# A change to a kernel

A Trainium2 kernel in raw Bass. Each change is traced through the code before it is run; then its result is given, and at the end why.

## The inputs

From the reference program:

~~~python
kernel_name = 'mk_decoder_preln_d1_seqx_r4_9a8624'
~~~

The reference program's inputs, by name, type and shape:

~~~text
x: float32 [8, 512, 256]
ctx_1024: float32 [8, 64, 256]
itok_BxS_8_8191: int32 [8, 512]
itok_BxS2_1_8191: int32 [8, 64]
mask_BxSxS2_if1: int32 [8, 512, 64]
L0_attn_Wq: float32 [256, 256]
L0_attn_Wk: float32 [256, 256]
L0_attn_Wv: float32 [256, 256]
L0_attn_Wf: float32 [256, 256]
L0_attn_g_norm_w: float32 [64]
L0_attn_Wo: float32 [256, 256]
L0_xattn_W_q: float32 [256, 256]
L0_xattn_W_k: float32 [256, 256]
L0_xattn_W_v: float32 [256, 256]
L0_xattn_W_o: float32 [256, 256]
L0_ffn_Wr: float32 [256, 8]
L0_ffn_W1: float32 [8, 256, 1024]
L0_ffn_W3: float32 [8, 256, 1024]
L0_ffn_W2: float32 [8, 1024, 256]
~~~

## The kernel

This version passes the check below. Parts that the changes do not touch are left out, as marked.

~~~python
from contextlib import ExitStack
import concourse.bass as bass
import numpy as np
from concourse import mybir
ALU = mybir.AluOpType
ACT = mybir.ActivationFunctionType
AX = mybir.AxisListType
F32 = mybir.dt.float32
I32 = mybir.dt.int32
U32 = mybir.dt.uint32
F32R = mybir.dt.float32r
BF16 = mybir.dt.bfloat16
P = 128
# ... lines 14 to 21 left out
XH, XD, KL = 16, 16, 64
# ... lines 23 to 27 left out
E, F, TOPK = 8, 1024, 2
# ... lines 29 to 32 left out
GPE = CAP // GS
NG = E * GPE
# ... lines 35 to 51 left out
def decoder_layer(nc, x, qpos, kpos, mask, ctx_t, wq, wk, wv, wf, gnorm, wo,
# ... lines 53 to 57 left out
    with ctx:
# ... lines 59 to 89 left out
        before = part1("before", [P, P], BF16)
# ... lines 91 to 112 left out
        xin = part1("xin", [P, 4, D])
# ... lines 114 to 122 left out
        up, down = part1("up", [P, 2, D]), part1("down", [P, D])
# ... lines 124 to 143 left out
        mask_i = part1("mask_i", [P, 2, KL], I32)
# ... lines 145 to 203 left out
        x_landed = [sem(f"x_landed{i}") for i in range(4)]
        mask_landed = [sem(f"mask_landed{i}") for i in range(2)]
# ... lines 206 to 213 left out
        logits_mm, lg_ok, lgm_ok, lgd_ok, be_ok, bsum_ok, floor_ok, bp_ok, p_mm, p_ok, mix_mm, mix_ok = sems(
            "logits_mm lg_ok lgm_ok lgd_ok be_ok bsum_ok floor_ok bp_ok p_mm p_ok mix_mm mix_ok")
        read_mm, sq_ok, bss_ok, ms_ok, bw_ok, bo_ok, o_mm, o_ok, y_mm, x1_ok = sems(
            "read_mm sq_ok bss_ok ms_ok bw_ok bo_ok o_mm o_ok y_mm x1_ok")
        send_step = sem("send_step")
        x_stats, x_vared, x_rstded, x_normed, x_cols_mm, x_cols_ok, xq_mm, xq_ok = sems(
            "x_stats x_vared x_rstded x_normed x_cols_mm x_cols_ok xq_mm xq_ok")
        kbd_ok, vbd_ok, hid_ok, query_rows_ok, xs_mm, sc_ok, scm_ok, ex_ok = sems(
            "kbd_ok vbd_ok hid_ok query_rows_ok xs_mm sc_ok scm_ok ex_ok")
        et_mm, et_ok, av_mm, xln_ok, xrec_ok, xot_ok, xy_mm, x2_ok = sems(
            "et_mm et_ok av_mm xln_ok xrec_ok xot_ok xy_mm x2_ok")
        r_stats, r_vared, r_rstded, r_normed, r_cols_mm, r_cols_ok, rlg_mm, rlg_ok = sems(
            "r_stats r_vared r_rstded r_normed r_cols_mm r_cols_ok rlg_mm rlg_ok")
        topi_ok, both_ok, gap_ok, re_ok, cnt_mm, place_ok, taken_ok, slots_ok, route_step, halves_zeroed = sems(
            "topi_ok both_ok gap_ok re_ok cnt_mm place_ok taken_ok slots_ok route_step halves_zeroed")
        down_ok, decay_ok, kt_ok, both_g_ok = sems("down_ok decay_ok kt_ok both_g_ok")
        left = dict(f_cols=f_cols_ok, qk=qk_ok, vf=g_ok, gates=gates_ok, decay_cols=h_ok, ks_cols=ks_ok, sums=z_ok,
                    scores0=a_ok, scores1=a_ok, logits=lg_ok, p_cols=p_ok, mix0=mix_ok, mix1=mix_ok, read=bo_ok, o_cols=o_ok, y=x1_ok,
                    x_cols=query_rows_ok, xq=xq_ok, x_scores0=sc_ok, x_scores1=sc_ok, e_cols0=et_ok, e_cols1=et_ok,
                    values=xot_ok, xy=x2_ok, r_cols=r_cols_ok, r_logits=rlg_ok, counts=taken_ok)
        sent = [sem(f"sent{i}") for i in range(4)]
        raw_landed = [sem(f"raw_landed{m}") for m in range(3)]
        w_hi_ok, w_lo_ok, xe_hi_ok, h_hi_ok, h_lo_ok = sems("w_hi_ok w_lo_ok xe_hi_ok h_hi_ok h_lo_ok")
        xe_landed = sem("xe_landed")
        xet_mm, xet_ok, up_mm, silu_ok, gated_ok, dn_mm, y_ok = sems("xet_mm xet_ok up_mm silu_ok gated_ok dn_mm y_ok")
        added, held, turned = sem("added"), sem("held"), sem("turned")
        about_landed, blocks_landed = ([sem(f"{t}{i}") for i in range(2)] for t in ("about_landed", "blocks_landed"))
        x2_stored = [sem(f"x2_stored{i}") for i in range(2)]
        spare_stored = sem("spare_stored")
        def over_chunks(step, behind=None):
            def at(b, c):
                def run(lag, work):
                    n = b * CPB + c - lag
                    if 0 <= n < NCH:
                        work(n, (c - lag) % CPB, b + (c - lag) // CPB)
                return run
            for s in range(NCH):
                step(at(s // CPB, s % CPB))
            for c in range(LAGS):
                step(at(B, c))
                if behind is not None:
                    behind(c)
        def bank_left(pe, name, n):
            turn = next(t for t in turns if name in [x for x, _ in t])
            i = [x for x, _ in turn].index(name)
            lag = turn[i][1]
            for j, (other, other_lag) in enumerate(turn):
                m = n + lag - other_lag - (1 if j >= i else 0)
                if isinstance(n, int):
                    m = min(m, NCH - 1)
                    if m >= 0:
                        pe.wait_ge(left[other], m + 1)
                elif j == (i - 1) % len(turn):
                    pe.wait_ge(left[other], m + 1)
        def over_groups(eng, step):
            for j in range(GPL):
                step(0, j)
            with eng.Fori(1, E // 2 - 1) as d:
                for j in range(GPL):
                    step(d, j)
            for j in range(GPL):
                step(E // 2 - 1, j)
        def splits(d, j, f):
            e, g = 2 * d + j // GPE, j % GPE
            if g in (1, 2, 3) and f in (3, 6) and not is_last(e, E - 1):
                return e + 1, (g - 1) * 2 + (f == 6)
            return None
        def later(n, k):
            return not isinstance(n, int) or n >= k
        def is_last(n, last):
            return isinstance(n, int) and n == last
        CONSTS = 11 + XH
        W_LOADS = 7 + B
        CHUNK_CONSTS = 10
        x_rows = x.rearrange("b (c p) d -> (b c p) d", p=P)
        mask_rows = mask.rearrange("b t k -> (b t) k")
        block = ctx.enter_context(nc.Block())
        @block.sync
        def _(sp):
            def feat(w):
# ... lines 294 to 299 stand in the diff
            sp.dma_start(ctx_s[:, :, :], feat(ctx_t)).then_inc(ctx_landed, 16)
            for j, w in ((1, xwk_t), (2, xwv_t)):
                sp.dma_start(xw[:, j, :, :], feat(w)).then_inc(ctx_landed, 16)
            sp.dma_start(wo_raw[:, :, :], feat(wo)).then_inc(w_landed, 16)
            gcol = gnorm.rearrange("(m a) -> m a", a=1)
            sp.dma_start(gn[0:M, :], gcol).then_inc(w_landed, 16)
            sp.dma_start(gn[M:2 * M, :], gcol).then_inc(w_landed, 16)
            for j, w in ((0, xwq_t), (3, xwo_t)):
                sp.dma_start(xw[:, j, :, :], feat(w)).then_inc(w_landed, 16)
            sp.dma_start(wr_s[:, :, :], feat(wr)).then_inc(w_landed, 16)
# ... lines 310 to 315 stand in the diff
                    sp.dma_start(out[SPARE:SPARE + P, :], empty[:, 0:D]).then_inc(spare_stored, 16)
                rows = xe_dram[j * SLOTS // 4:(j + 1) * SLOTS // 4, :].rearrange("(r p) d -> p r d", p=P)
                sp.dma_start(rows, empty[:, :].rearrange("p (r d) -> p r d", r=1).to_broadcast([P, SLOTS // P // 4, ROW]))\
                  .then_inc(zeros_sent, 16)
            def load_expert(e):
                for m, (w, tiles) in enumerate(((w1, KT), (w3, KT), (w2, FT))):
                    sp.dma_start(raw[m][:, :, :].rearrange("p i n -> p (i n)").rearrange("p (k n) -> p k n", k=tiles),
                                 w[bass.ds(e, 1), :, :].rearrange("a (k p) n -> p (a k) n", p=P))\
                      .then_inc(raw_landed[m], 16)
            def load_key_rows(b):
                if later(b, 1):
                    sp.wait_ge(xs_mm, b * CPB)
                sp.dma_start(key_rows[ONES_AT:ONES_AT + PARTS, :, :], key_dram[:, bass.ds(b * XH, XH), :])\
                  .then_inc(key_rows_landed, 16)
            def load_places(n):
                if later(n, 1):
                    sp.wait_ge(xs_mm, n)
                sp.dma_start(query_rows[PLACES_AT:BIAS_ROWS, :], query_dram[bass.ds(n, 1), :, :].rearrange("a r t -> (a r) t"))\
                  .then_inc(places_landed, 16)
            def key_biases():
                sp.wait_ge(consts_step, CONSTS)
                for j in range(PARTS):
# ... lines 338 to 343 stand in the diff
                for j in range(PARTS):
                    sp.dma_start(query_dram[:, j * PARTS:(j + 1) * PARTS, :], qp_part[0:NCH, :, :]).then_inc(parts_stored, 16)
                sp.wait_ge(parts_stored, 64)
                load_key_rows(0)
                load_places(0)
            def store_x2(n, par):
                sp.wait_ge(x2_ok, n + 1)
# ... lines 351 to 365 stand in the diff
                if later(s, X2_LAG):
                    store_x2(s - X2_LAG, (c - X2_LAG) % 2)
            for c in range(2 * CPB):
# ... lines 369 to 376 stand in the diff
            for s in range(2 * CPB, NCH):
                step(s // CPB, s % CPB, s < NCH - 1)
            load_places(NCH - 1)
            for n in range(NCH - X2_LAG, NCH):
                store_x2(n, n % 2)
            def load_blocks(g, par):
                rows = xe_dram[bass.ds(g * GS, GS), 0:D].rearrange("(i r) (k j c) -> k j r i c", r=BLOCK, k=KT, c=BLOCK)
                for k in range(KT):
                    for j in range(P // BLOCK):
                        to = x_blocks[j * BLOCK:(j + 1) * BLOCK, par, k * GS:(k + 1) * GS]
                        sp.dma_start(to.rearrange("r (i c) -> r i c", c=BLOCK), rows[k, j]).then_inc(blocks_landed[par], 16)
            def load_about(g, par):
                sp.dma_start(about[:, par, :, :], xe_dram[bass.ds(g * GS, GS), D:ROW].rearrange("(a p) d -> p a d", p=P))\
                  .then_inc(about_landed[par], 16)
            for i in range(4):
                sp.wait_ge(sent[i], 16 * NCH // 2)
            sp.dma_start(xe[:, 0, :, :], xe_dram[0:GS, :].rearrange("(a p) d -> p a d", p=P)).then_inc(xe_landed, 16)
            load_blocks(1, 1)
            for g in range(2):
                load_about(g, g)
            def group(d, j):
                g, par = d * GPL + j, j % 2
                if not isinstance(g, int) or g + 2 < NG:
                    if later(g, 1):
                        sp.wait_ge(turned, g)
                    load_blocks(g + 2, par)
                if later(g, 1) and not is_last(g, NG - 1):
                    sp.wait_ge(y_ok, g)
                    load_about(g + 1, 1 - par)
                if j % GPE == 0 and not (isinstance(d, int) and 2 * d + j // GPE == E - 1):
                    e = 2 * d + j // GPE
# ... lines 408 to 413 stand in the diff
            pool.wait_ge(consts_made, 1)
            pool.iota(empty[:, D:D + 1], [[0, 1]], base=SPARE, channel_multiplier=1,
                      allow_small_or_imprecise_dtypes=True).then_inc(consts_made, 1)
            pool.iota(token_no[:, :], [[P, NCH]], base=0, channel_multiplier=1,
                      allow_small_or_imprecise_dtypes=True).then_inc(consts_made, 1)
            def hold(i):
                return pool.tensor_tensor(idle_g[:, i:i + 1], half[:, 0:1], half[:, 0:1], ALU.add)
            def power(n, var, rstd, ready, done, used):
                if later(n, 1):
                    pool.wait_ge(used, n)
                pool.wait_ge(ready, n + 1)
                pool.tensor_tensor(rstd[:, :], var[:, :], neg_half[:, 0:var.shape[1]], ALU.pow).then_inc(done, 1)
            def f_power(n, c, b):
                power(n, f_var, f_rstd, f_vared, f_rstded, f_normed)
            pool.memset(ident[:, :], 0.0).then_inc(chunk_consts, 1)
            pool.memset(ones[:, :], 1.0).then_inc(chunk_consts, 1)
            pool.memset(half[:, :], 0.5).then_inc(chunk_consts, 1)
            pool.memset(neg_half[:, :], -0.5).then_inc(chunk_consts, 1)
            pool.memset(neg_one[:, :], -1.0).then_inc(chunk_consts, 1)
            pool.memset(taken[:, :], 0.0).then_inc(chunk_consts, 1)
            pool.iota(expert_no[:, :], [[1, E]], base=0, channel_multiplier=0,
                      allow_small_or_imprecise_dtypes=True).then_inc(chunk_consts, 1)
            pool.wait_ge(chunk_consts, 3)
            pool.affine_select(out=ident[:, :], in_=ident[:, :], compare_op=ALU.not_equal, fill=1.0,
                               base=0, pattern=[[-1, P]], channel_multiplier=1).then_inc(chunk_consts, 1)
            pool.affine_select(out=tri_half[:, :], in_=half[:, :], compare_op=ALU.is_ge, fill=-0.5,
                               base=0, pattern=[[1, P]], channel_multiplier=-1).then_inc(chunk_consts, 1)
            pool.affine_select(out=causal[:, :], in_=ones[:, :], compare_op=ALU.is_ge, fill=0.0,
                               base=0, pattern=[[1, P]], channel_multiplier=-1).then_inc(chunk_consts, 1)
            pool.wait_ge(chunk_consts, CHUNK_CONSTS)
            f_power(0, 0, 0)
            pool.memset(all_b[:, :], 1.0).then_inc(consts_step, 1)
            for h in range(XH):
                pool.memset(slopes[:, h:h + 1], SLOPE[h]).then_inc(consts_step, 1)
            pool.wait_ge(consts_step, 1 + XH)
            pool.affine_select(out=before[:, :], in_=all_b[:, :], compare_op=ALU.is_gt, fill=0.0,
                               base=0, pattern=[[1, P]], channel_multiplier=-1).then_inc(consts_step, 1)
            for tile, n, w in ((diag16, HPT, XD), (pair_of, 2, KL)):
                pool.affine_select(out=tile[:, :], in_=ones[:, 0:n], compare_op=ALU.is_ge, fill=0.0,
                                   base=0, pattern=[[-w, n]], channel_multiplier=1).then_inc(consts_step, 1)
            pool.wait_ge(consts_step, 4 + XH)
            for tile, n, w in ((diag16, HPT, XD), (pair_of, 2, KL)):
                pool.affine_select(out=tile[:, :], in_=tile[:, :], compare_op=ALU.is_ge, fill=0.0,
                                   base=w - 1, pattern=[[w, n]], channel_multiplier=-1).then_inc(consts_step, 1)
            pool.affine_select(out=slope_of[:, :, :],
                               in_=slopes[:, :].rearrange("p (b h) -> p b h", b=1).to_broadcast([P, B, XH]),
                               compare_op=ALU.is_equal, fill=0.0, base=0, pattern=[[-XH, B], [-1, XH]],
                               channel_multiplier=1).then_inc(consts_step, 1)
            pool.memset(key_rows[:, :, :], 0.0).then_inc(consts_step, 1)
            pool.memset(query_rows[:, :], 1.0).then_inc(consts_step, 1)
            pool.wait_ge(consts_step, 9 + XH)
            pool.affine_select(out=key_rows[0:KL, :, :], in_=key_rows[0:KL, :, :], compare_op=ALU.not_equal, fill=1.0,
                               base=0, pattern=[[0, XH], [-1, KL]], channel_multiplier=1).then_inc(consts_step, 1)
            pool.tensor_tensor(diag4[:, :], diag16[:, 0:HPT // 2], diag16[:, HPT // 2:HPT], ALU.add).then_inc(consts_step, 1)
            pool.wait_ge(consts_step, CONSTS)
            for j in range(PARTS):
                if j == 0:
                    pool.tensor_scalar(sl[:, 0, :], slopes[:, :], -1.0, None, ALU.mult).then_inc(sl_step, 1)
                else:
                    pool.tensor_tensor(sl[:, j, :], sl[:, j - 1, :], sl_part[:, j - 1, :], ALU.subtract).then_inc(sl_step, 1)
                pool.wait_ge(sl_step, 3 * j + 1)
                pool.tensor_copy(sl_part[:, j, :], sl[:, j, :]).then_inc(sl_step, 1)
                pool.wait_ge(sl_step, 3 * j + 2)
                pool.tensor_copy(sl_wide[:, j, :, :], sl_part[:, j, :].rearrange("p (h a) -> p h a", a=1)
                                 .to_broadcast([P, XH, KL])).then_inc(sl_step, 1)
            def x_power(n, c, b):
                power(n, x_var, x_rstd, x_vared, x_rstded, x_normed)
            def r_power(n, c, b):
                power(n, r_var, r_rstd, r_vared, r_rstded, r_normed)
            def both_gates(n, c, b):
                if c:
                    if later(n, 1):
                        pool.wait_ge(gates_mm, n)
                    pool.wait_ge(g_ok, n + 1)
                    pool.tensor_tensor(g_both[:, :], g_s[:, c % 2, :], g_s[:, 1 - c % 2, :], ALU.add).then_inc(both_g_ok, 1)
            def head_power(n, c, b):
                power(n, b_ms, b_w, ms_ok, bw_ok, bo_ok)
            def keys(n, c, b):
                if c == 0:
                    if later(n, 1):
                        pool.wait_ge(xs_mm, n)
                    else:
                        pool.wait_ge(k_made, 1)
                    for h in range(KT):
                        pool.tensor_tensor(
                            k_bd[:, h, :, :],
                            k_all[:, h, bass.ds(b * KL, KL)].rearrange("p (a k) -> p a k", a=1)
                            .to_broadcast([P, HPT // 2, KL]),
                            diag4[:, :].rearrange("p (h a) -> p h a", a=1).to_broadcast([P, HPT // 2, KL]),
                            ALU.mult).then_inc(kbd_ok, 1)
            def values(n, c, b):
                if c == 0:
                    if later(n, 1):
                        pool.wait_ge(av_mm, n)
                    else:
                        pool.wait_ge(v_made, B)
                    pool.tensor_copy(v_bd[:, :, :].rearrange("p j n -> p (j n)"),
                                     v_all[:, bass.ds(b, 1), :, :].rearrange("p a j n -> p (a j n)"))\
                        .then_inc(vbd_ok, 1)
            def hidden_keys(n, c, b):
                pool.wait_ge(mask_landed[c % 2], (n - c % 2) * 8 + 16)
                if later(n, 1):
                    pool.wait_ge(x_cols_mm, n)
                hold(2)
                pool.tensor_scalar(hid[:, :], mask_i[:, c % 2, :], 0.0, -HIDDEN, ALU.is_equal, ALU.mult)\
                    .then_inc(hid_ok, 1)
            def send_rows(n, c, b):
                par = c % 2
                if not later(n, 1):
                    pool.wait_ge(zeros_sent, 64)
                pool.wait_ge(re_ok, n + 1)
                hold(0)
                pool.tensor_scalar(r_den[:, :], r_e[:, :], 1.0, 1e-12, ALU.add, ALU.add).then_inc(send_step, 1)
                pool.wait_ge(send_step, n * SEND_STEPS + 1)
                pool.tensor_tensor(r_p[:, :], r_den[:, :], neg_one[:, :], ALU.pow).then_inc(send_step, 1)
                pool.tensor_copy(r_xn[:, par, :, D:D + 1],
                                 token_no[:, bass.ds(n, 1)].rearrange("p (a b) -> p a b", b=1).to_broadcast([P, 2, 1]))
                pool.wait_ge(send_step, n * SEND_STEPS + 2)
                pool.tensor_tensor(r_xn[:, par, 1, D + 1:ROW], r_p[:, :], r_e[:, :], ALU.mult)
                pool.tensor_copy(r_xn[:, par, 0, D + 1:ROW], r_p[:, :]).then_inc(send_step, 1)
                pool.wait_ge(slots_ok, n + 1)
                pool.wait_ge(r_normed, n + 1)
                pool.wait_ge(send_step, n * SEND_STEPS + SEND_STEPS)
                pool.tensor_tensor(idle_s[:, 0:1], half[:, 0:1], half[:, 0:1], ALU.add)
                for k in range(2):
                    pool.indirect_dma_start(
                        out=xe_dram, out_offset=bass.IndirectOffsetOnAxis(ap=send[:, par, k:k + 1], axis=0),
                        in_=r_xn[:, par, k, :], in_offset=None, bounds_check=SLOTS - 1, oob_is_err=False)\
                        .then_inc(sent[2 * par + k], 16)
            def f_power_later(n, c, b):
                if later(n, 1):
                    f_power(n, c, b)
            def step(run):
                run(4, r_power)
                run(3, values)
                run(2, x_power)
                run(0, f_power_later)
                run(5, send_rows)
                run(1, keys)
                run(1, hidden_keys)
                run(1, head_power)
                run(0, both_gates)
            over_chunks(step)
            for i in range(2):
                pool.wait_ge(x2_stored[i], 16 * NCH // 2)
            pool.wait_ge(spare_stored, 16)
            def add_rows(g, par):
                pool.wait_ge(y_ok, g + 1)
                for a in range(2):
# ... lines 563 to 569 stand in the diff
                        out=out, out_offset=bass.IndirectOffsetOnAxis(ap=token[par][a][:, :], axis=0),
                        in_=y_s[:, par, a, :], in_offset=None, compute_op=ALU.add).then_inc(added, 16)
# ... lines 572 to 578 stand in the diff
            act.wait_ge(chunk_consts, CHUNK_CONSTS)
            def evacuate(n, dst, src, ready, used, done, amount=1.0):
                if later(n, 1):
                    act.wait_ge(used, n)
                act.wait_ge(ready, n + 1)
                act.activation(dst, src, ACT.Copy, scale=amount).then_inc(done, 1)
            def two(t):
                return t.rearrange("p (k t) -> p k t", k=2)
            def f_columns(n, c, b):
                evacuate(n, f_xnt[:, :, :], two(tile["f_cols"][:, 0:D]), f_cols_mm, qk_mm, f_cols_ok)
            def x_columns(n, c, b):
                evacuate(n, x_xnt[:, :, :], two(tile["x_cols"][:, 0:D]), x_cols_mm, xq_mm, x_cols_ok)
                if later(n, 1):
                    act.wait_ge(xs_mm, n)
                else:
                    act.wait_ge(consts_step, CONSTS)
                act.activation(query_rows[0:KL, :], tile["x_cols"][0:KL, D:D + P], ACT.Copy).then_inc(query_rows_ok, 1)
            def r_columns(n, c, b):
                evacuate(n, r_xnt[:, :, :], two(tile["r_cols"][:, 0:D]), r_cols_mm, rlg_mm, r_cols_ok)
            def x_queries(n, c, b):
                evacuate(n, xq_t[:, :, :], two(tile["xq"][:, 0:D]), xq_mm, xs_mm, xq_ok, XSCALE)
            def o_columns(n, c, b):
                evacuate(n, o_t[:, :, :], two(tile["o_cols"][:, 0:D]), o_mm, y_mm, o_ok)
            def x_denominators(n, c, b):
                act.wait_ge(av_mm, n + 1)
                act.activation(x_ln[:, :, :], two(tile["values"][:, D:2 * D]), ACT.Ln, bias=1.0).then_inc(xln_ok, 1)
                act.wait_ge(xln_ok, n + 1)
                if later(n, 1):
                    act.wait_ge(xot_ok, n)
                act.activation(x_rec[:, :, :], x_ln[:, :, :], ACT.Exp, scale=-1.0).then_inc(xrec_ok, 1)
            def ks_columns(n, c, b):
                if later(n, 1):
                    act.wait_ge(mix_mm, n)
                act.wait_ge(ks_mm, n + 1)
                act.activation(k_t[:, :, :], two(tile["ks_cols"][:, 0:D]), ACT.Copy).then_inc(kt_ok, 1)
                act.activation(s_t[:, :, :], two(tile["ks_cols"][:, D:2 * D]), ACT.Copy).then_inc(ks_ok, 1)
            def e_columns(n, c, b):
                if later(n, 1):
                    act.wait_ge(av_mm, n)
                act.wait_ge(et_mm, n + 1)
                for k in range(2):
                    last = act.activation(e_t[:, 4 * k:4 * k + 4, :],
                                          tile[f"e_cols{k}"].rearrange("p (k t) -> p k t", k=4), ACT.Copy)
                last.then_inc(et_ok, 1)
            def context_keys(n, c, b):
                if not later(n, 1):
                    act.wait_ge(ctx_mm, 1)
                    for k in range(KT):
                        last = act.activation(k_all[:, k, :], tile[KEYS_AT[k]], ACT.Copy)
                    last.then_inc(k_made, 1)
            def p_columns(n, c, b):
                evacuate(n, p_t[:, :, :], two(tile["p_cols"][:, 0:D]), p_mm, read_mm, p_ok)
            def f_absolute(n, c, b):
                act.wait_ge(vf_mm, n + 1)
                act.activation(f_abs[:, :], tile["vf"][:, D:2 * D], ACT.Abs).then_inc(abs_ok, 1)
                if later(n, 2):
                    act.wait_ge(read_mm, n - 1)
                act.activation(v_s[:, c % 2, :], tile["vf"][:, 0:D], ACT.Copy).then_inc(v_ok, 1)
                act.wait_ge(abs_ok, n + 1)
                act.activation(f_e[:, :], f_abs[:, :], ACT.Exp, scale=-1.0).then_inc(fe_ok, 1)
                act.wait_ge(fe_ok, n + 1)
                if later(n, 1):
                    act.wait_ge(g_ok, n)
                act.activation(f_l[:, :], f_e[:, :], ACT.Ln, bias=1.0).then_inc(fl_ok, 1)
            def qk_sigmoid(n, c, b):
                act.wait_ge(qk_mm, n + 1)
                act.activation(qk_e[:, :], tile["qk"], ACT.Exp, scale=-1.0).then_inc(e_ok, 1)
                act.wait_ge(e_ok, n + 1)
                act.activation(qk_l[:, :], qk_e[:, :], ACT.Ln, bias=1.0).then_inc(l_ok, 1)
                act.wait_ge(l_ok, n + 1)
                if later(n, 1):
                    act.wait_ge(qk_ok, n)
                act.activation(qk_s[:, :], qk_l[:, :], ACT.Exp, scale=-1.0).then_inc(sig_ok, 1)
            def one_minus(n, c, b):
                act.wait_ge(g_ok, n + 1)
                if later(n, 1):
                    act.wait_ge(s_ok, n)
                act.activation(one_less[:, :], g_s[:, c % 2, :], ACT.Exp, scale=1 / GATE_NORM).then_inc(less_ok, 1)
            def gates(n, c, b):
                act.wait_ge(gates_mm, n + 1)
# ... lines 659 to 729 left out
            def group(d, j):
                g, par = d * GPL + j, j % 2
                for f in range(FT):
# ... lines 733 to 739 left out
                    if f == 2 and not is_last(g, NG - 1):
# ... lines 741 to 749 left out
        def _(dve):
# ... lines 751 to 818 left out
            def f_statistics(n, c, b):
                dve.wait_ge(x_landed[c], (n - c) * 4 + 16)
                statistics(n, xin[:, c, :], f_st, f_mv, f_var, f_stats, f_vared, f_rstded)
            def f_norm(n, c, b):
                if later(n, 1):
                    dve.wait_ge(f_cols_mm, n)
                norm(n, xin[:, c, :], f_xn[:, :], f_mv, f_rstd, f_rstded, f_normed)
# ... lines 826 to 849 left out
            def start_states(n, c, b):
# ... lines 851 to 858 left out
                else:
                    for i in range(2):
                        own = (slice(M * i, M * i + M), slice(0, 2), slice(M * i, M * i + M))
                        dve.tensor_tensor(hk[c % 2][own], zk[own], two(decay[:, :])[own], ALU.mult)
                        last = dve.tensor_tensor(
# ... lines 864 to 920 left out
            def residual1(n, c, b):
                dve.wait_ge(y_mm, n + 1)
                dve.tensor_tensor(x1[:, c % 2, :], tile["y"][:, 0:D], xin[:, c, :], ALU.add).then_inc(x1_ok, 1)
            def x_statistics(n, c, b):
                dve.wait_ge(x1_ok, n + 1)
# ... lines 926 to 1082 left out
            def results(g, par):
                dve.wait_ge(dn_mm, g + 1)
                if later(g, 2):
                    dve.wait_ge(added, (g - 1) * 32)
# ... lines 1087 to 1093 left out
            def last_results():
                dve.wait_ge(added, (NG - 2) * 32)
                dve.wait_ge(about_landed[1], (NG - 2) * 8 + 16)
                for a in range(2):
                    dve.tensor_copy(token[1][a][:, :], about[:, 1, a, 0:1])
                for a in range(2):
                    dve.wait_ge(dn_mm, NG + a)
                    dve.tensor_scalar(y_s[:, 1, a, :], last_rows[a], about[:, 1, a, 1:2], None, ALU.mult).then_inc(y_ok, 1)
            columns(0, 0, bank[0][:, :])
            def group(d, j):
                g, par = d * GPL + j, j % 2
                for f in range(FT):
                    if f == FT // 2 and is_last(g, NG - 1):
# ... lines 1107 to 1110 left out
                    if f == 1 and not is_last(g, NG - 1):
                        turn(g + 1, 1 - par)
                    if f == 3 and not is_last(g, NG - 1):
# ... lines 1114 to 1118 left out
                if later(g, 1) and not is_last(g, NG - 1):
# ... lines 1120 to 1123 left out
        def _(pe):
# ... lines 1125 to 1407 left out
            def last_results():
                par, w = (NG - 1) % 2, w_s[1][2]
                pe.wait_ge(h_lo_ok, NG * FT)
                pe.wait_ge(y_ok, NG - 2)
# ... lines 1412 to 1416 left out
            def group(d, j):
# ... lines 1418 to 1420 left out
                if is_last(g, NG - 1):
# ... lines 1422 to 1449 left out
    args.append(nc.dram_tensor("out_dram", (B * T + P, D), F32, kind="ExternalOutput").ap())
    decoder_layer(nc, *args)
    return run_bass_kernel_spmd(nc, [arrays], core_ids=[0]).results[0]["out_dram"][:B * T].reshape(B, T, D)
~~~

## The check

Each version is built for the chip and then run in the instruction-level simulator with its race detector on. The run must end, and the outputs must be finite and agree with the reference within bounds. A version can fail by a data race, a semaphore race, a deadlock, NaN or inf, wrong values, a read of memory that it has not written, or a refusal by the build. The simulator fills memory that was never written with NaN and refuses most reads of bytes that still belong to an earlier tile. The race detector takes semaphore waits and drains, with what follows from them, as order. Queue order serves between TensorE's matmuls and transposes, except in the row-tile case below; on another engine it does not order a compute instruction's write after an earlier compute instruction's read, whatever the distance. It also counts as data races, when nothing orders them, two engines on one PSUM bank and 32-partition quadrant, reads included; two matmuls from different row tiles of one tiling mode into one bank and quadrant; and two Pool instructions in which different Q7 cores both read or both write the same 16 partitions, the cores being counted from each operand's start partition. A wait on an engine's compute instruction covers its earlier compute instructions. Most reads of SBUF or PSUM bytes last written under another tensor's name are refused, padding included.

## Change 1, to the kernel above

~~~diff
--- before.py
+++ after.py
@@ -294,6 +294,8 @@
                 return w.rearrange("(k p) n -> p k n", p=P)
             def load_x(n, c):
                 sp.dma_start(xin[:, c, :], x_rows[bass.ds(n * P, P), :]).then_inc(x_landed[c], 16)
+            def load_mask(n, c):
+                sp.dma_start(mask_i[:, c, :], mask_rows[bass.ds(n * P, P), :]).then_inc(mask_landed[c], 16)
             load_x(0, 0)
             for j, w, landed in ((2, wv, vf_landed), (3, wf, vf_landed), (0, wq, qk_landed), (1, wk, qk_landed)):
                 sp.dma_start(w_in[:, :, j * D:(j + 1) * D], feat(w)).then_inc(landed, 16)
@@ -310,6 +312,10 @@
             sp.dma_start(qp_i[:, :], qpos).then_inc(w_landed, 16)
             for b in range(B):
                 sp.dma_start(kp_i[b * XH:(b + 1) * XH, :], kpos[b:b + 1, :].to_broadcast([XH, KL])).then_inc(w_landed, 16)
+            for n in range(1, 4):
+                load_x(n, n)
+            for n in range(2):
+                load_mask(n, n)
             def empty_rows(j):
                 if j == 0:
                     sp.wait_ge(consts_made, 3)
@@ -338,6 +344,8 @@
                     sp.wait_ge(sl_step, 3 * j + 3)
                     rows = slice(PLACES_AT + j * PARTS, PLACES_AT + (j + 1) * PARTS)
                     sp.dma_start(key_rows[rows, :, :], sl_wide[0:PARTS, j, :, :]).then_inc(sl_landed, 16)
+                for j in range(2):
+                    empty_rows(j)
                 sp.wait_ge(kb_step, 9)
                 sp.dma_start(key_dram.rearrange("i p k -> p i k"), kb_part[:, :, :]).then_inc(parts_stored, 16)
                 sp.wait_ge(qp_step, 7)
@@ -351,15 +359,12 @@
                 sp.dma_start(out[bass.ds(n * P, P), :], x2[:, par, :]).then_inc(x2_stored[par], 16)
             def step(b, c, x_on=True):
                 s = b * CPB + c
-                if x_on:
-                    nxt = (c + 1) % 4
-                    if later(s, 3):
-                        sp.wait_ge(x1_ok, s - 2)
-                    sp.dma_start(xin[:, nxt, :], x_rows[bass.ds((s + 1) * P, P), :]).then_inc(x_landed[nxt], 16)
+                if x_on and later(s, 3):
+                    sp.wait_ge(x1_ok, s - 2)
+                    load_x(s + 1, (c + 1) % 4)
                 if later(s, 2):
                     sp.wait_ge(hid_ok, s - 1)
-                sp.dma_start(mask_i[:, c % 2, :], mask_rows[bass.ds(s * P, P), :]).then_inc(mask_landed[c % 2], 16)
-                if later(s, 2):
+                    load_mask(s, c % 2)
                     load_places(s - 1)
                 if c == 1 and later(b, 1):
                     load_key_rows(b)
@@ -369,8 +374,8 @@
                 step(c // CPB, c % CPB)
                 if c == 0:
                     key_biases()
-                if c < 4:
-                    empty_rows(c)
+                if c in (1, 2):
+                    empty_rows(c + 1)
             sp.wait_ge(ctx_mm, 1 + B // 2)
             sp.wait_ge(sl_landed, 16 * PARTS)
             load_expert(0)
@@ -408,6 +413,7 @@
                     sp.wait_ge(w_lo_ok, (e + 1) * PIECES)
                     load_expert(e + 1)
             over_groups(sp, group)
+            sp.wait_ge(added, NG * 32)
         @block.gpsimd
         def _(pool):
             pool.memset(empty[:, :], 0.0).then_inc(consts_made, 1)
@@ -563,7 +569,8 @@
                     if a and is_last(g, NG - 1):
                         pool.wait_ge(y_ok, NG + 1)
                     if a or later(g, 1):
-                        pool.wait_ge(added, g * 32 + a * 16)
+                        if not (a and is_last(g, NG - 1)):
+                            pool.wait_ge(added, g * 32 + a * 16)
                         pool.wait_ge(held, g * 2 + a)
                     hold(1).then_inc(held, 1)
                     pool.indirect_dma_start(
@@ -572,7 +579,6 @@
             def group(d, j):
                 add_rows(d * GPL + j, j % 2)
             over_groups(pool, group)
-            pool.wait_ge(added, NG * 32)
         @block.scalar
         def _(act):
             act.preload_act_table_set("natural_log_exp_and_others")
~~~

### Trace

1. The diff, in order.
   - Hunk 1 adds `load_mask`, which writes `mask_i[:, c, :]` and increments `mask_landed[c]`.
   - Hunk 2 loads x chunks 1 to 3 and mask chunks 0 and 1 up front.
   - Hunk 3 calls `empty_rows(0)` and `empty_rows(1)` inside `key_biases`.
   - Hunk 4 restricts the x load to `later(s, 3)` and the mask load to `later(s, 2)`.
   - Hunk 5 calls `empty_rows(2)` and `empty_rows(3)` at c = 1 and 2.
   - Hunk 6 adds a final SP wait, `added >= NG * 32`.
   - Hunk 7 drops the `added` wait before the last group's second scatter-add.
   - Hunk 8 removes Pool's final wait on `added`.

2. x loads, by count. `f_statistics` waits `x_landed[c] >= (n - c) * 4 + 16`. With four x slots and one increment of 16 per batch this gives CPB = 4. Chunks 0, 1, 2 and 3 go to slots 0, 1, 2 and 3, one load each, so each semaphore reaches 16. At s = 3 SP waits `x1_ok >= 1` and loads chunk 4 into slot 0. The last reader of chunk 0 in that slot is `residual1`, which increments `x1_ok`. At s = 4, `x1_ok >= 2` guards slot 1. At s = NCH - 2 the load is chunk NCH - 1 into slot 3; at s = NCH - 1, `x_on` is false. No chunk is doubled or missed, and two loads of one slot never fly together.

3. Mask loads. Chunks 0 and 1 land in slots 0 and 1 with 16 each. At s = 2 SP waits `hid_ok >= 1`, then loads chunk 2 into slot 0. `hidden_keys` for n = 2 waits `(2 - 0) * 8 + 16 = 32`, which matches. At s = 3 the wait is `hid_ok >= 2` and slot 1 is loaded; n = 3 waits 2 * 8 + 16 = 32. At s = NCH - 1 the guard is `hid_ok >= NCH - 2`, whose chunk NCH - 3 held the same slot. `load_places(s - 1)` remains under the same condition as before.

4. Could the early loads overwrite something? `xin` and `mask_i` are allocations of their own, and nothing printed writes `mask_i` or slots 1 to 3 of `xin` before. The new loads precede every SP wait of this part, so they cannot block. Whether a left-out line aliases them is not visible.

5. Could moving `empty_rows` deadlock? `empty_rows(0)` waits `consts_made >= 3`. Pool makes it with the memset of `empty`, the iota of `empty[:, D:D + 1]` and the iota of `token_no`, all before any wait on SP's work. Rows 0 to 3 are still each sent once, giving `zeros_sent` = 64, which `send_rows` needs at lag 5. SP sends index 3 at c = 2, before it waits on any late chunk. This closes. The spare rows of `out` are still stored once, under j == 0, and Pool still waits `spare_stored >= 16` before adding.

6. The last waits. The total of `added` is 32 per group, so NG * 32 is reached once both last DMAs complete, and SP's wait needs every increment. Pool's wait is removed, yet the block still has SP holding the end. DVE's `last_results` waits `(NG - 2) * 32`. Pool's first DMA of group NG - 1 still waits `(NG - 1) * 32`, so no later increment can help meet DVE's wait.

7. Hunk 7 in numbers. For g = NG - 1, a = 0: `y_ok >= NG`, `added >= (NG - 1) * 32`, `held >= 2 * NG - 2`, hold, then an indirect DMA with `compute_op=ALU.add` into `out`. For a = 1: `y_ok >= NG + 1`, then only `held >= 2 * NG - 1`. `held` counts the small Pool add `hold(1)`, issued before the first DMA, and so says nothing about that DMA. `y_ok >= NG + 1` comes from DVE's `last_results`, which waits on `dn_mm`, and on `added` only for `(NG - 2) * 32`. Hence nothing orders the a = 1 add after completion of the a = 0 add.

8. Can the two adds name the same rows of `out`? Real tokens inside one expert's group are distinct, since a token picks an expert once. Unused slots are another matter. `empty[:, D:D + 1]` is an iota with `base=SPARE, channel_multiplier=1`, and it is sent to `xe_dram` with the row split `(r p)`. So an unused slot at partition p carries SPARE + p whatever its 128-row block. Both halves of a group read `(a p)`, so unused slots at p in a = 0 and in a = 1 both carry SPARE + p. `out` has only P = 128 spare rows, B * T + P in all. The 128 distinct values keep one DMA free of duplicates, while the removed wait kept the two DMAs apart.

9. Does the last group have unused slots in both halves? GPE is 4 by the use of g in (1, 2, 3) and GS is 256 by the two 128-row halves, so CAP is 1024. The group covers slots 768 to 1023 of expert 7. Slots past capacity are dropped by `bounds_check`. If expert 7 has fewer than 896 tokens, both halves hold spare entries; below 769, all 128 rows coincide. The token count sits in left-out lines, so this is likely rather than proven.

10. Would this be harmful? The spare weights are 0.0, so the sums stay right and the returned rows exclude the spares. The Trainium skill's DMA page says an accumulate reads its destination and writes it later, with nothing holding the bytes, and that DMAs on one queue are not ordered. Two such accesses of one DRAM row with neither a semaphore wait nor a drain between them are a data race by the check's terms.

11. Could the checker ignore scatters? `send_rows` issues two scatters to `xe_dram` with no wait between them, but their slots are distinct. That fits a checker that looks at actual rows, and it does not show that overlapping rows are accepted.

12. Forecast: the load reordering holds in every count. The exposed place is the pair of final scatter-adds, whose spare rows SPARE + p are shared and whose completion wait is gone. A data race on `out` is expected. What remains uncertain is the load of the last expert and how finely the detector follows indirect rows.

Verdict before the run: it fails with a data race (chance of passing: 40 in 100).

### Result

The version failed with a data race.

~~~text
RaceCondition: Single-core race (core 0)
READ(out_dram) without proper synchronization with prior op WRITE(out_dram) that updates added to 1264, but this READ only waited on added >= 1248. Both are SDMA packets (numbered per (queue, engine) ring, over the whole run, in the order their producers registered them): prior is packet #142 on SWDGE queue 0 (qPoolDynamic) engine 8; current is packet #143 on SWDGE queue 0 (qPoolDynamic) engine 8: same ring (engine 8), but no packet from #142 up to (not including) #143 carries DMB, and a bit on the later packet itself orders nothing before it. Remedy: DMB on the earlier packet (or one between  [cut]
Prior Instruction I-2930 :  PL DMACopy out=[dt.float32@out_dram_set:[[256, 4224], [1, 256]]] in=[dt.float32@y_s_set+512:[[1024, 128], [1, 256]], dt.uint32@token10_set:[[1, 128], [1, 1]], R[Pool_last_index_2928]] queue=qPoolDynamic mode=Copy oob_is_err=True cce_op=AluOpType.add single_packet=False ant_dge_precooked=False  update:S[added]+=16
Current Instruction I-2936 :  PL DMACopy out=[dt.float32@out_dram_set:[[256, 4224], [1, 256]]] in=[dt.float32@y_s_set+768:[[1024, 128], [1, 256]], dt.uint32@token11_set:[[1, 128], [1, 1]], R[Pool_last_index_2934]] queue=qPoolDynamic mode=Copy oob_is_err=True cce_op=AluOpType.add single_packet=False ant_dge_precooked=False  update:S[added]+=16
~~~

## Trying a fix

Step 7 found this fault. The message's 1248 is 39 * 32, so g = 39, NG = 40: the a = 0 add raises `added` to 1264, yet the a = 1 add waited only for 1248. The repair supplies the omitted `g * 32 + a * 16` wait.

~~~diff
--- before.py
+++ after.py
@@ -570,6 +570,5 @@
                         pool.wait_ge(y_ok, NG + 1)
                     if a or later(g, 1):
-                        if not (a and is_last(g, NG - 1)):
-                            pool.wait_ge(added, g * 32 + a * 16)
+                        pool.wait_ge(added, g * 32 + a * 16)
                         pool.wait_ge(held, g * 2 + a)
                     hold(1).then_inc(held, 1)
~~~

With g = 39 and a = 1 Pool again waits for `added` to reach 1264, the full count of the a = 0 add, before it issues the second one. No other increment can fill that count. The wait cannot deadlock, since the first add is already issued. SP's closing wait for 1280 remains reachable and covers both adds. The remaining risk is a fault later in the run, such as in the moved final wait, which the first race hid. Chance of passing: 94 in 100.

The patched version passed the check.

The run confirms that the patch cures the fault: the last group's second add again starts after the first one's full count (the patched version was not run on a chip). What it gives up is part of the change, all of hunk 7. The moved loads and the closing wait on SP stayed in and passed.

## Why change 1 failed

The rule that decides the case is that on one ring a read is not ordered after an earlier packet's write, and that an accumulate reads its destination and writes it later. The message applies the first half, and the Trainium skill's DMA page states both. Before the change, Pool's wait for the first add's full completion count protected these lines.

The message names no row. The routing lines are left out, so shared rows other than the spare ones are unlikely rather than excluded. A lost add on a chip would then likely leave the returned result intact (not run), since `[:B * T]` discards the spare rows; the hazard itself is real on shared rows.

The trace in hindsight. The forecast was right. Step 7 decided it, with step 8 naming the spare rows that are likely shared.

Step 9 is false: "GPE is 4" and "CAP is 1024". From NG = 40, GPE = 5 and CAP = 1280. The last group holds slots 1024 to 1279, not "slots 768 to 1023". Both halves hold spares below 1152 tokens, not "fewer than 896"; all 128 rows coincide at 1024 or fewer, not "below 769".

Step 9 also leaned on left-out lines for the load; the message's 4224 rows give 4096 tokens, averaging 1024 per expert.

The runs settle that this pair is reported without the wait and accepted with it. They do not settle step 11, whether the detector follows actual rows. The trace named no second fault, and the patched version showed none.

To carry over. When a change drops a semaphore wait between an accumulating DMA and another access of the same tensor, check what else orders the second access after the first one's completion, and whether the two can touch the same bytes. Where indices choose the rows, count the padding entries too.
